# Edge message aggregation, top-one expert routing and expert feed-forward layers

A Trainium2 kernel in raw Bass, and a series of changes to it. Each change is traced through the code, then its result is given.

The kernel runs in phases, each an `nc.Block` with one program per engine and counting semaphores between the engines. The edge phase takes 1024 edges a step, gathers and normalises node rows, sums rows that share a target by matmul, and scatters the sums into `agg` with accumulating transfers. The routing phase adds `agg` to `x`, normalises, computes gate logits in `ps_L` and expert ranks in `ps_R`, and sends a record for each token into `slots`. The expert phase reads those records unit by unit and runs two matrix layers with weights split into high and low parts. Many buffers are rings indexed by step, and a slot is reused after a wait on the count that its last reader raises.

## The inputs

The reference program's inputs, by name, type and shape:

~~~text
x: float32 [50000, 256]
src: int32 [25000]
dst: int32 [25000]
edge_weight: float32 [25000]
L0_ffn_gate_w: float32 [256, 8]
L0_ffn_gate_b: float32 [8]
L0_ffn_w1: float32 [8, 256, 1024]
L0_ffn_b1: float32 [8, 1024]
L0_ffn_w2: float32 [8, 1024, 256]
L0_ffn_b2: float32 [8, 256]
~~~

## The kernel

This version passes the check below. Parts that the changes do not touch are left out, as marked.

~~~python
import math
from contextlib import ExitStack
import concourse.bass as bass
from concourse import mybir
ALU = mybir.AluOpType
ACT = mybir.ActivationFunctionType
AX = mybir.AxisListType
F32 = mybir.dt.float32
F32R = mybir.dt.float32r
F16 = mybir.dt.float16
I32 = mybir.dt.int32
U8 = mybir.dt.uint8
P = 128
G = 8
STEP = G * P
EPS = 1e-5
CAPACITY_FACTOR = 1.25
FLAG = float(1 << 20)
MEAN, RSTD, TOKEN, LOGIT = 0, 1, 2, 3
RING = 8
AGGS = 4
class Count:
    def __init__(self, base):
        self.base, self.n = base, 0
    def inc(self):
        self.n += 1
        return 1
    def now(self):
        return self.base + self.n
HOLD = 12
INPUTS = 6
def steps(eng, total, unroll, body):
    for r in range(unroll):
        body(0, r)
    with eng.Fori(1, total // unroll) as i:
        for r in range(unroll):
            body(i, r)
    for r in range(total % unroll):
        body(total // unroll, r)
def edge_and_constants(nc, ctx, t):
    x, src, dst, weight = t["x"], t["src"], t["dst"], t["weight"]
    agg = t["agg"]
    N, D = x.shape
    M = src.shape[0]
    S = -(-M // STEP)
    LAST = S - 1
    REPEATED = S * STEP - M
    assert REPEATED < STEP and LAST % HOLD == 0
    def base_of(i, r):
        return M - STEP if (isinstance(i, int) and HOLD * i + r == LAST) else i * (HOLD * STEP) + r * STEP
    def sb(name, shape, dt):
        return ctx.enter_context(nc.sbuf_tensor(name, shape, dt))
    def sem(name):
        return ctx.enter_context(nc.semaphore(name))
    zeros = sb("zeros16", [P, 16 * D], F16)
    src_row = sb("src_row", [P, INPUTS, STEP], I32)
    src_col = sb("src_col", [P, INPUTS, G], I32)
    dst_col = sb("dst_col", [P, HOLD, G], I32)
    w_col = sb("w_col", [P, INPUTS, G], F32)
    w16 = sb("w16", [P, 2, G], F16)
    w32 = sb("w32", [P, 2, G], F32)
    srcf = sb("srcf", [P, 2, G], F32)
    rows = sb("rows", [P, INPUTS, G, D], F32)
    same = sb("same", [P, 2, G, STEP], F16)
    earlier = sb("earlier", [P, 2, G, P], F16)
    stats = sb("e_stats", [P, G, 6], F32)
# ... lines 67 to 71 left out
    norm16 = sb("norm16", [P, 2, G, D], F16)
    sums = sb("sums", [P, HOLD, G, D], F16)
    spare_i = sb("spare_i", [P, G], I32)
    spare = sb("spare", [P, G], F32)
    shift = sb("shift", [P, G], F32)
    target = sb("target", [P, HOLD, G], I32)
    ones, before, ident, eps = t["ones"], t["before"], t["ident"], t["eps"]
    ps_sum = ctx.enter_context(nc.psum_tensor("ps_sum", [P, G, D], F32))
    ps_cnt = ctx.enter_context(nc.psum_tensor("ps_cnt", [P, 512], F32))
# ... lines 81 to 83 left out
    agg_zeroed = sem("agg_zeroed")
    dst_loaded = [sem(f"dst_loaded{r}") for r in range(HOLD)]
    idx_loaded = [sem(f"idx_loaded{r}") for r in range(INPUTS)]
    gathered = [sem(f"gathered{r}") for r in range(INPUTS)]
    added = [sem(f"added{r}") for r in range(HOLD)]
    masks_ready = sem("masks_ready")
    stats_ready = sem("e_stats_ready")
# ... lines 91 to 99 left out
    BANKS = G * D // 512
    PER_BANK = G // BANKS
    turn = lambda i, r: (HOLD // INPUTS) * i + r // INPUTS
    row_view = lambda ap: ap.rearrange("(p c) -> p c", c=G)
    agg_v = agg.rearrange("(p b r) d -> b p (r d)", p=P, r=16)
    ZEROS = agg_v.shape[0]
    assert S // HOLD >= 2
    with nc.Block() as block:
        @block.sync
        def _(sp):
            def zero(count):
                for _ in range(count):
                    b = next(parts, None)
                    if b is not None:
                        sp.dma_start(agg_v[b], zeros[:]).then_inc(agg_zeroed, 16)
            def load(i, r):
                s, h = HOLD * i + r, r % INPUTS
                b = base_of(i, r)
                if not (isinstance(i, int) and INPUTS <= s < HOLD):
                    sp.dma_start(dst_col[:, r, :], row_view(dst[bass.ds(b, STEP)])).then_inc(dst_loaded[r], 16)
                if not (isinstance(i, int) and s < INPUTS):
                    sp.wait_ge(edge_done, s + 1 - INPUTS)
                sp.dma_start(src_col[:, h, :], row_view(src[bass.ds(b, STEP)])).then_inc(idx_loaded[h], 16)
                sp.dma_start(w_col[:, h, :], row_view(weight[bass.ds(b, STEP)])).then_inc(idx_loaded[h], 16)
                sp.dma_start(src_row[:, h, :], src[bass.ds(b, STEP)].partition_broadcast(P))\
                    .then_inc(idx_loaded[h], 16)
                if isinstance(i, int) and i == 0 and r >= INPUTS - 1:
                    if r == INPUTS - 1:
                        for q in range(INPUTS, HOLD):
                            sp.dma_start(dst_col[:, q, :], row_view(dst[q * STEP:(q + 1) * STEP]))\
                                .then_inc(dst_loaded[q], 16)
                        sp.wait_ge(set_up, 1)
                    zero(ZEROS - 4 * 3 if r == INPUTS - 1 else 3)
            parts = iter(range(ZEROS))
            steps(sp, S, HOLD, load)
            assert next(parts, None) is None
            w1, w2, raw = t["w1"], t["w2"], t["raw"]
            WF = raw.shape[1] // 2
            sp.dma_start(raw[:, 0:WF].rearrange("p (k f) -> p k f", k=w1.shape[1] // P),
                         w1[0].rearrange("(k p) f -> p k f", p=P)).then_inc(weights_loaded, 16)
            sp.dma_start(raw[:, WF:2 * WF].rearrange("p (k d) -> p k d", k=w2.shape[1] // P),
                         w2[0].rearrange("(k p) d -> p k d", p=P)).then_inc(weights_loaded, 16)
            sp.wait_ge(weights_loaded, 32)
        @block.gpsimd
        def _(pool):
            pool.memset(before[:], 1.0).then_inc(pool_set, 1)
            pool.memset(ident[:], 0.0).then_inc(pool_set, 1)
            pool.iota(spare_i[:], [[P, G]], base=N, channel_multiplier=1).then_inc(pool_set, 1)
            pool.wait_ge(pool_set, 3)
            pool.affine_select(out=before[:], in_=before[:], compare_op=ALU.is_gt, fill=0.0, base=0,
                               pattern=[[1, P]], channel_multiplier=-1).then_inc(pool_set, 1)
            pool.affine_select(out=ident[:], in_=ident[:], compare_op=ALU.not_equal, fill=1.0, base=0,
                               pattern=[[-1, P]], channel_multiplier=1).then_inc(pool_set, 1)
            def gather(s, c):
                r, h = s % HOLD, s % INPUTS
                if c == 0:
                    pool.wait_ge(dst_loaded[r], 16 * (s // HOLD + 1))
                    pool.nop(nofuse=True)
                    if s >= INPUTS:
                        pool.wait_ge(edge_done, s + 1 - INPUTS)
                        pool.nop(nofuse=True)
                pool.indirect_dma_start(
                    out=rows[:, h, c, :], out_offset=None, in_=x[:, :],
                    in_offset=bass.IndirectOffsetOnAxis(ap=dst_col[:, r, c:c + 1], axis=0),
                ).then_inc(gathered[h], 16)
            def scatter(s):
                r = s % HOLD
                pool.wait_ge(edge_done, s + 1)
                pool.wait_ge(sums_out, BANKS * (s + 1))
# ... lines 169 to 171 left out
                else:
                    pool.wait_ge(added[(s - 1) % HOLD], 16 * G * ((s - 1) // HOLD + 1))
                    pool.nop(nofuse=True)
                for c in range(G):
                    pool.indirect_dma_start(
                        out=agg[:, :], out_offset=bass.IndirectOffsetOnAxis(ap=target[:, r, c:c + 1], axis=0),
                        in_=sums[:, r, c, :], in_offset=None, compute_op=ALU.add,
                    ).then_inc(added[r], 16)
            HEAD = (INPUTS + 4) * G
            SPREAD = S * G - HEAD
# ... lines 182 to 189 left out
            for r in range(HOLD):
                pool.wait_ge(added[r], 16 * G * (S // HOLD + (r < S % HOLD)))
        @block.scalar
        def _(act):
            act.wait_ge(set_up, 2)
            def normalise(i, r):
                s, h, q = HOLD * i + r, r % 2, r % INPUTS
                act.wait_ge(stats_ready, s + 1)
                act.activation(std[:, h, :], mv[:, h, :, 1], ACT.Sqrt, bias=eps[:, 0:1]).then_inc(std_ready, 1)
                act.wait_ge(scale_ready, s + 1)
                if not (isinstance(i, int) and s < 2):
                    act.wait_ge(msg_ready, s - 1)
                for c in range(G):
                    last = act.activation(norm16[:, h, c, :], rows[:, q, c, :], ACT.Identity,
                                          bias=offset[:, h, c:c + 1], scale=rstd[:, h, c:c + 1])
                last.then_inc(norm_done, 1)
            def copy_sums(i, r):
                s = HOLD * i + r
                if not (isinstance(i, int) and i == 0):
                    act.wait_ge(added[r], 16 * G * i)
                for b in range(BANKS):
                    act.wait_ge(summed, BANKS * s + b + 1)
                    part = slice(b * PER_BANK, (b + 1) * PER_BANK)
                    act.activation(sums[:, r, part, :], ps_sum[:, part, :], ACT.Copy).then_inc(sums_out, 1)
            def body(i, r):
                normalise(i, r)
                if not (isinstance(i, int) and HOLD * i + r == 0):
                    copy_sums(*((i, r - 1) if r else (i - 1, HOLD - 1)))
            steps(act, S, HOLD, body)
            copy_sums(S // HOLD, LAST % HOLD)
        @block.vector
        def _(v):
# ... lines 222 to 227 left out
            SET, PER = 1, 6
# ... lines 229 to 285 left out
        def _(pe):
            def body(i, r):
                s, h = HOLD * i + r, r % 2
                seen = lambda b, c: same[:, h, b, :].rearrange("j (p a) -> j a p", a=G)[:, c, :]
                pe.wait_ge(masks_ready, s + 1)
                if not (isinstance(i, int) and s == 0):
                    pe.wait_ge(edge_done, s)
                for c in range(G):
                    for b in range(c):
                        pe.matmul(ps_cnt[:, c:c + 1], seen(b, c), ones[:, 0:1], start=(b == 0), stop=False)
                    last = pe.matmul(ps_cnt[:, c:c + 1], earlier[:, h, c, :], ones[:, 0:1],
                                     start=(c == 0), stop=True)
                last.then_inc(counted, 1)
                pe.wait_ge(msg_ready, s + 1)
                for k in range(BANKS):
                    if not (isinstance(i, int) and s == 0):
                        pe.wait_ge(sums_out, BANKS * (s - 1) + k + 1)
                    for c in range(k * PER_BANK, (k + 1) * PER_BANK):
                        for b in range(G):
                            last = pe.matmul(ps_sum[:, c, :], seen(b, c), msg[:, h, b, :],
                                             start=(b == 0), stop=(b == G - 1))
                    last.then_inc(summed, 1)
            steps(pe, S, HOLD, body)
def route_tokens(nc, ctx, t):
    x, agg, slots, out = t["x"], t["agg"], t["slots"], t["out"]
    gate_w, gate_b = t["gate_w"], t["gate_b"]
    N, D = x.shape
    E = gate_w.shape[1]
    KD = D // P
    W = slots.shape[1]
    C, QUEUE, UNIT, UMAX = t["C"], t["QUEUE"], t["UNIT"], t["UMAX"]
    S = -(-N // STEP)
    LAST = S - 1
    REPEATED = S * STEP - N
    assert LAST % RING == 0 and RING % AGGS == 0 and S // RING >= 3
    def base_of(i, r):
        s = RING * i + r
        return N - STEP if (isinstance(i, int) and s == LAST) else i * (RING * STEP) + r * STEP
    def next_of(i, r):
        return (i, r + 1) if r + 1 < RING else (i + 1, 0)
    def before_of(i, r, back):
        return (i, r - back) if r >= back else (i - 1, r - back + RING)
    def sb(name, shape, dt):
        return ctx.enter_context(nc.sbuf_tensor(name, shape, dt))
    def sem(name):
        return ctx.enter_context(nc.semaphore(name))
# ... lines 332 to 335 left out
    hT = sb("hT", [P, G * KD, P], F32)
    gw = sb("gw", [P, KD, E], F32)
    b1, b1c, blank = t["b1"], t["b1c"], t["blank"]
    B1 = b1c.shape[1]
    BLANK = blank.shape[1] * P
    b1r = sb("b1r", [B1, P], F32)
    gb = sb("gb", [P, E], F32)
    ident16 = sb("ident16", [P, P], F16)
    stats = sb("t_stats", [P, G, 6], F32)
# ... lines 345 to 357 left out
    top = sb("top", [P, G], F32)
    best = sb("best", [P, 2, G], F32)
    hot = sb("hot", [P, 2, G, E], F16)
    place = sb("place", [P, 2, G + 1, E], F32)
    own = sb("own", [P, G, E], F32)
    where = sb("where", [P, G], F32)
    full = sb("full", [P, G], F32)
    slot_i = sb("slot_i", [P, RING, G], I32)
    ones, before, ident, eps = t["ones"], t["before"], t["ident"], t["eps"]
    ps_A = ctx.enter_context(nc.psum_tensor("ps_A", [P, G, D], F32))
    ps_T = ctx.enter_context(nc.psum_tensor("ps_T", [P, 2, 4, P], F32))
    ps_L = ctx.enter_context(nc.psum_tensor("ps_L", [P, 512], F32))
    ps_R = ctx.enter_context(nc.psum_tensor("ps_R", [P, 512], F32))
    logits = ps_L[:, 0:G * E].rearrange("p (g e) -> p g e", g=G)
    ranks = ps_R[:, 0:(G + 1) * E].rearrange("p (g e) -> p g e", g=G + 1)
    bound_i = sb("bound_i", [1, E, UMAX], I32)
    filled = sb("filled", [1, E], F32)
    queued = sb("queued", [1, E], F32)
    over = sb("over", [1, E, UMAX], F32)
    beyond = sb("beyond", [1, E, UMAX], F32)
    count = sb("count", [1, E], F32)
    wholes = sb("wholes", [1, E], F32)
    halves = sb("halves", [1, E], F32)
    begin = sb("begin", [1, E + 1], F32)
    offset = sb("offset", [1, E], F32)
    half_at = sb("half_at", [1, E], F32)
    first_unit, first_row, first_blank = t["first_unit"], t["first_row"], t["first_blank"]
    half_unit, half_row = t["half_unit"], t["half_row"]
    consts = sem("t_consts")
    b1_turned = sem("b1_turned")
    b1_ready = sem("b1_ready")
    blank_set = sem("blank_set")
    counts_ready = sem("counts_ready")
    blanked = sem("blanked")
    split = sem("t_split")
    pool_set = sem("t_pool_set")
# ... lines 394 to 406 left out
    hot_ready = sem("hot_ready")
    ranked = sem("ranked")
    slot_ready = sem("slot_ready")
    out_written = [sem(f"out_written{r}") for r in range(RING)]
    sent = [sem(f"sent{r}") for r in range(RING)]
    step = sem("t_step")
    scaled = sem("t_scaled")
    chosen = sem("t_chosen")
    placed = sem("t_placed")
    BANKS = G * KD * P // 512
    PER_BANK = G * KD // BANKS
    LEAD = 3
    with nc.Block() as block:
        @block.sync
        def _(sp):
            def load(i, r):
                s = RING * i + r
                b = base_of(i, r)
                if not (isinstance(i, int) and s < AGGS):
                    sp.wait_ge(agg_up, s + 1 - AGGS)
                    sp.nop(nofuse=True)
                sp.dma_start(at[:, r % AGGS], agg[bass.ds(b, STEP), :].rearrange("(p g) d -> p g d", g=G))\
                    .then_inc(agg_loaded[r % AGGS], 16)
                if not (isinstance(i, int) and i == 0):
                    sp.wait_ge(out_written[r], 16 * i)
                    sp.nop(nofuse=True)
                    sp.wait_ge(h_ready, BANKS * (s + 1 - RING))
                    sp.nop(nofuse=True)
                sp.dma_start(x1[:, r], x[bass.ds(b, STEP), :].rearrange("(p g) d -> p g d", g=G))\
                    .then_inc(x_loaded[r], 16)
            def store(i, r):
                sp.wait_ge(x1_ready, RING * i + r + 1)
                sp.nop(nofuse=True)
                sp.dma_start(out[bass.ds(base_of(i, r), STEP), :].rearrange("(p g) d -> p g d", g=G), x1[:, r])\
                    .then_inc(out_written[r], 16)
            def body(i, r):
                if not (isinstance(i, int) and RING * i + r < LEAD):
                    store(*before_of(i, r, LEAD))
                load(i, r)
                if isinstance(i, int) and RING * i + r == 0:
                    sp.dma_start(gw[:], gate_w.rearrange("(k p) e -> p k e", p=P)).then_inc(consts, 16)
                    sp.dma_start(gb[:], gate_b.partition_broadcast(P)).then_inc(consts, 16)
                    sp.dma_start(b1r[:], b1.rearrange("e (k p) -> (e k) p", p=P)).then_inc(consts, 16)
            steps(sp, S, RING, body)
            n = S // RING
            for back in range(LEAD - 1, 0, -1):
                store(*before_of(n, 0, back))
            sp.wait_ge(out_written[RING - 1], 16 * n)
            store(n, 0)
            for r in range(RING):
                sp.wait_ge(out_written[r], 16 * (n + (r == 0)))
            sp.wait_ge(counts_ready, 1)
            sp.wait_ge(blank_set, 2)
            for e in range(E):
                row = sp.value_load(first_blank[0:1, e:e + 1], min_val=0, max_val=E * QUEUE - BLANK)
                sp.dma_start(slots[bass.ds(row, BLANK), :].rearrange("(p s) w -> p s w", p=P), blank[:])\
                    .then_inc(blanked, 16)
            sp.wait_ge(blanked, 16 * E)
        @block.gpsimd
        def _(pool):
            pool.iota(token_i[:], [[1, G]], base=0, channel_multiplier=G).then_inc(pool_set, 1)
            pool.iota(expert_i[:], [[1, E]], base=0, channel_multiplier=0).then_inc(pool_set, 1)
            pool.iota(bound_i[:], [[0, E], [UNIT, UMAX]], base=0, channel_multiplier=0).then_inc(pool_set, 1)
            pool.memset(fresh[:], 1.0).then_inc(pool_set, 1)
            pool.memset(upto[:], 1.0).then_inc(pool_set, 1)
            pool.wait_ge(pool_set, 5)
            pool.affine_select(out=fresh[:], in_=fresh[:], compare_op=ALU.is_ge, fill=0.0, base=-REPEATED,
                               pattern=[[1, G]], channel_multiplier=G).then_inc(pool_set, 1)
            pool.affine_select(out=upto[:], in_=upto[:], compare_op=ALU.is_ge, fill=0.0, base=0,
                               pattern=[[1, P]], channel_multiplier=-1).then_inc(pool_set, 1)
            raw, whi, wlo = t["raw"], t["whi"], t["wlo"]
            PIECE = 512
            parts = [slice(c, c + PIECE) for c in range(0, raw.shape[1], PIECE)]
            for part in parts:
                last = pool.tensor_copy(whi[:, 0, part], raw[:, part])
            last.then_inc(split, 1)
            pool.wait_ge(split, 1)
            for part in parts:
                last = pool.tensor_tensor(wlo[:, 0, part], raw[:, part], whi[:, 0, part].bitcast(F32), ALU.subtract)
            last.then_inc(split, 1)
            def body(i, r):
                s = RING * i + r
                pool.wait_ge(slot_ready, s + 1)
                pool.wait_ge(token_next, s + 1)
                pool.nop(nofuse=True)
                for g in range(G):
                    pool.indirect_dma_start(
                        out=slots[:, :], out_offset=bass.IndirectOffsetOnAxis(ap=slot_i[:, r, g:g + 1], axis=0),
                        in_=rec[:, r, g, :], in_offset=None, bounds_check=E * QUEUE - 1, oob_is_err=False,
                    ).then_inc(sent[r], 16)
            steps(pool, S, RING, body)
            for r in range(RING):
                pool.wait_ge(sent[r], 16 * G * (S // RING + (r < S % RING)))
# ... lines 500 to 519 left out
            def body(i, r):
                s = RING * i + r
                q = r % 2
                number(i, r)
                act.wait_ge(norm_ready, s + 1)
                if not (isinstance(i, int) and s < 2):
                    act.wait_ge(turned, BANKS * (s - 1))
                act.nop(nofuse=True)
                def normalise(k):
                    for g in range(k * G // BANKS, (k + 1) * G // BANKS):
                        last = act.activation(h[:, q, g, :], x1[:, r, g, :], ACT.Identity,
                                              bias=shift[:, q, g:g + 1], scale=rec[:, r, g, RSTD:RSTD + 1])
                    last.then_inc(h_ready, 1)
                def copy(k):
                    if k == 0 and not (isinstance(i, int) and s < 1):
                        act.wait_ge(gated, s)
                    act.wait_ge(turned, BANKS * s + k + 1)
                    part = slice(k * PER_BANK, (k + 1) * PER_BANK)
                    act.activation(hT[:, part, :], ps_T[:, k % 2], ACT.Copy).then_inc(hT_ready, 1)
                normalise(0)
                normalise(1)
                if not (isinstance(i, int) and s == LAST):
                    deviation(*next_of(i, r))
                copy(0)
                normalise(2)
                copy(1)
                normalise(3)
                copy(2)
                copy(3)
# ... lines 549 to 551 left out
        def _(pe):
            def aggregate(i, r):
                s = RING * i + r
                pe.wait_ge(agg_loaded[r % AGGS], 16 * ((RING // AGGS) * i + r // AGGS + 1))
                if not (isinstance(i, int) and s == 0):
                    pe.wait_ge(x1_ready, s)
                for g in range(G):
                    last = pe.matmul(ps_A[:, g, :], ident16[:], at[:, r % AGGS, g, :], start=True, stop=True)
                last.then_inc(agg_up, 1)
            def rank(i, r):
                s = RING * i + r
                q = r % 2
                pe.wait_ge(hot_ready, s + 1)
                if not (isinstance(i, int) and s < 1):
                    pe.wait_ge(slot_ready, s)
                for g in range(G):
                    pe.matmul(ranks[:, 0:g + 1, :], before[:],
                              hot[:, q, g, :].unsqueeze(1).broadcast_to([P, g + 1, E]),
                              start=(g == 0), stop=False, skip_group_check=True)
                for g in range(G - 1):
                    pe.matmul(ranks[:, g + 1:G, :], upto[:],
                              hot[:, q, g, :].unsqueeze(1).broadcast_to([P, G - 1 - g, E]),
                              start=False, stop=False, skip_group_check=True)
                for g in range(G):
                    last = pe.matmul(ranks[:, G, :], ones[:], hot[:, q, g, :],
                                     start=False, stop=(g == G - 1), skip_group_check=True)
                last.then_inc(ranked, 1)
            def gate(i, r, k):
                s = RING * i + r
                q = r % 2
                pe.wait_ge(hT_ready, BANKS * s + k + 1)
                if k == 0:
                    if not (isinstance(i, int) and s < 1):
                        pe.wait_ge(hot_ready, s)
                    pe.matmul(logits, ident[:], gb[:].unsqueeze(1).broadcast_to([P, G, E]),
                              start=True, stop=False, skip_group_check=True)
                for g in range(k * G // BANKS, (k + 1) * G // BANKS):
                    for kd in range(KD):
                        last = pe.matmul(logits[:, g, :], hT[:, g * KD + kd, :], gw[:, kd, :],
                                         start=False, stop=(kd == KD - 1), skip_group_check=True)
                if k == BANKS - 1:
                    last.then_inc(gated, 1)
            def turn(i, r, k):
                s = RING * i + r
                q = r % 2
                pe.wait_ge(h_ready, BANKS * s + k + 1)
                if not (isinstance(i, int) and s < 1 and k < 2):
                    pe.wait_ge(hT_ready, BANKS * s + k - 1)
                for n in range(PER_BANK):
                    g, kd = divmod(k * PER_BANK + n, KD)
                    last = pe.transpose(ps_T[:, k % 2, n, :], h[:, q, g, kd * P:(kd + 1) * P], ident[:])
                last.then_inc(turned, 1)
            def body(i, r):
                s = RING * i + r
                turn(i, r, 0)
                turn(i, r, 1)
                if isinstance(i, int) and s == 0:
                    aggregate(0, 2)
                else:
                    rank(*before_of(i, r, 1))
                gate(i, r, 0)
                turn(i, r, 2)
                gate(i, r, 1)
                turn(i, r, 3)
                gate(i, r, 2)
                if not (isinstance(i, int) and s > LAST - 3):
                    aggregate(*((i, r + 3) if r + 3 < RING else (i + 1, r + 3 - RING)))
                gate(i, r, 3)
            pe.wait_ge(vector_set, 1)
            aggregate(0, 0)
            pe.wait_ge(consts, 48)
            pe.transpose(ps_L[:, 0:B1], b1r[:], ident[0:B1, 0:B1]).then_inc(b1_turned, 1)
            aggregate(0, 1)
            pe.wait_ge(b1_ready, 1)
            n = S // RING
            for r in range(RING):
                body(0, r)
            with pe.Fori(1, n - 1) as i:
                for r in range(RING):
                    body(i, r)
# ... lines 632 to 636 left out
        def _(v):
            v.tensor_copy(ident16[:], ident[:])
            v.memset(stride[:], float(STEP))
            v.memset(repeat[:], -float(REPEATED))
            v.memset(place[:, 1, G, :], 0.0)
# ... lines 642 to 647 left out
            v.tensor_copy(token[:, 0, :], token_i[:]).then_inc(vector_set, 1)
            v.memset(blank[:], 0.0).then_inc(blank_set, 1)
            v.wait_ge(blank_set, 1)
            v.memset(blank[:, :, TOKEN:TOKEN + 1].bitcast(I32), 1 << 20).then_inc(blank_set, 1)
            SET = 2
            def add(i, r):
# ... lines 654 to 731 left out
            def body(i, r):
                s = RING * i + r
                two_on = (i, r + 2) if r + 2 < RING else (i + 1, r + 2 - RING)
                if not (isinstance(i, int) and s < 1):
                    choice(*before_of(i, r, 1))
                if isinstance(i, int) and s == 1:
                    slot(0, 0)
                if not (isinstance(i, int) and s > LAST - 2):
                    add(*two_on)
                    statistics(*two_on)
                if not (isinstance(i, int) and s < 2):
                    slot(*before_of(i, r, 1))
                if not (isinstance(i, int) and s == LAST):
                    scales(*next_of(i, r))
            add(0, 0)
            statistics(0, 0)
            v.wait_ge(b1_turned, 1)
            v.tensor_copy(b1c[:], ps_L[:, 0:B1]).then_inc(b1_ready, 1)
            scales(0, 0)
            add(0, 1)
# ... lines 752 to 767 left out
            v.scalar_tensor_tensor(out=filled[:], in0=expert[0:1, :], scalar=float(QUEUE), in1=queued[:],
                                   op0=ALU.mult, op1=ALU.add)
            v.tensor_tensor(over[:], queued[:].unsqueeze(2).broadcast_to([1, E, UMAX]), bound_i[:], ALU.is_gt)\
                .then_inc(step, n.inc())
            v.wait_ge(step, n.now())
            v.tensor_reduce(count[:], over[:], AX.X, ALU.add).then_inc(step, n.inc())
            v.tensor_scalar(queued[:], queued[:], -float(UNIT // 2), None, ALU.add).then_inc(step, n.inc())
            v.wait_ge(step, n.now())
            v.tensor_tensor(beyond[:], queued[:].unsqueeze(2).broadcast_to([1, E, UMAX]), bound_i[:], ALU.is_gt)\
                .then_inc(step, n.inc())
            v.tensor_scalar(wholes[:], count[:], -1.0, 1.0, ALU.add, ALU.max).then_inc(step, n.inc())
# ... lines 779 to 794 left out
            v.wait_ge(step, n.now())
            v.scalar_tensor_tensor(out=offset[:], in0=begin[:, 0:E], scalar=-float(UNIT), in1=offset[:],
                                   op0=ALU.mult, op1=ALU.add).then_inc(step, n.inc())
            v.wait_ge(step, n.now())
            v.scalar_tensor_tensor(out=half_at[:], in0=wholes[:], scalar=float(UNIT // 2), in1=offset[:],
                                   op0=ALU.mult, op1=ALU.add).then_inc(step, n.inc())
            v.wait_ge(step, n.now())
# ... lines 802 to 804 left out
            v.tensor_copy(first_row[:], offset[:])
            v.tensor_copy(first_blank[:], filled[:]).then_inc(counts_ready, 1)
def run_experts(nc, ctx, t):
    slots, out = t["slots"], t["out"]
    w1, w2, b2 = t["w1"], t["w2"], t["b2"]
    first_unit, first_row = t["first_unit"], t["first_row"]
    half_unit, half_row = t["half_unit"], t["half_row"]
    E, D, F = w1.shape
    N = out.shape[0]
    W = slots.shape[1]
    QUEUE, UNIT, UMAX = t["QUEUE"], t["UNIT"], t["UMAX"]
    KD, KF = D // P, F // P
    SUB = UNIT // P
    WF = KD * F
    assert KF * D == WF and E >= 6 and E % 2 == 0
    HUGE = 1e4
    LEAD, KEEP = 3, 4
    def sb(name, shape, dt):
        return ctx.enter_context(nc.sbuf_tensor(name, shape, dt))
    def sem(name):
        return ctx.enter_context(nc.semaphore(name))
    raw, whi, wlo = t["raw"], t["whi"], t["wlo"]
    b1c = t["b1c"]
    b1e = sb("b1e", [P, KF], F32)
    b2b = sb("b2b", [P, E, D], F32)
    b2e = sb("b2e", [P, D], F32)
    rec = sb("u_rec", [P, SUB, W], F32)
    own = sb("own_rec", [P, KEEP, SUB, W], F32)
    scales = sb("scales", [P, SUB, 2], F32)
    x1 = sb("u_x1", [P, SUB, D], F32)
    keep = sb("keep", [P, KEEP, SUB, D], F32)
    token = sb("u_token", [P, SUB], I32)
    hn = sb("hn", [P, SUB, D], F32)
    xhi = sb("xhi", [P, KD, UNIT], F32R)
    xlo = sb("xlo", [P, KD, UNIT], F32R)
    hm = sb("hm", [P, KF, UNIT], F32)
    hhi = sb("hhi", [P, KF, UNIT], F32R)
    hlo = sb("hlo", [P, KF, UNIT], F32R)
    ex = sb("ex", [P, SUB, E], F32)
    total = sb("total", [P, SUB], F32)
    prob = sb("prob", [P, SUB], F32)
    y = sb("y", [P, SUB, D], F32)
    low = sb("low", [P, SUB, D], F32)
    finite = sb("finite", [P, SUB, D], U8)
    yo = sb("yo", [P, SUB, D], F32)
    ident = t["ident"]
    ps_T = ctx.enter_context(nc.psum_tensor("u_T", [P, KD, UNIT], F32))
    ps_H = ctx.enter_context(nc.psum_tensor("u_H", [P, 2, UNIT], F32))
    ps_Y = ctx.enter_context(nc.psum_tensor("u_Y", [P, SUB, 512], F32))
    b2_loaded = sem("b2_loaded")
    x1_clear = sem("x1_clear")
    b1_own = sem("b1_own")
    b2_own = sem("b2_own")
    raw_loaded = sem("raw_loaded")
    split = sem("split")
    rec_loaded = sem("rec_loaded")
    gathered = sem("u_gathered")
    y_sent = sem("y_sent")
    y_clear = sem("y_clear")
    hn_ready = sem("hn_ready")
    ex_ready = sem("ex_ready")
    prob_ready = sem("prob_ready")
    turned = sem("u_turned")
    xhi_ready = sem("xhi_ready")
    x_ready = sem("x_ready")
    first_done = sem("first_done")
# ... lines 871 to 879 left out
    SEED = dict(y_clear=1, kept=1, prob_ready=1, hid_ready=KF, y_read=1, y_ready=KEEP,
# ... lines 881 to 883 left out
    def experts(eng, body):
        def one(e, buf):
            begin = eng.value_load(first_unit[0:1, bass.ds(e, 1)], min_val=0, max_val=(E - 1) * (UMAX + 1))
            end = eng.value_load(first_unit[0:1, bass.ds(e + 1, 1)], min_val=1, max_val=E * (UMAX + 1))
            body(e, buf, begin, end)
        one(0, 0)
# ... lines 890 to 894 left out
    def units(eng, e, begin, end, unit):
        half = eng.value_load(half_unit[0:1, bass.ds(e, 1)], min_val=1, max_val=E * (UMAX + 1))
        with eng.Fori(begin, half) as u:
            unit(u, SUB)
        with eng.Fori(half, end) as u:
            unit(u, SUB // 2)
    with nc.Block() as block:
        @block.sync
        def _(sp):
            def load(u, row):
                sp.dma_start(rec[:], slots[bass.ds(row, UNIT), :].rearrange("(s p) w -> p s w", p=P))\
                    .then_inc(rec_loaded, 16)
            def expert(e, buf, begin, end):
                at = sp.value_load(first_row[0:1, bass.ds(e, 1)], min_val=0, max_val=E * QUEUE - UNIT)
                def unit(u, row):
                    sp.wait_ge(kept, u + SEED["kept"])
                    sp.nop(nofuse=True)
                    load(u, row.with_bounds(min_val=0, max_val=E * QUEUE - UNIT))
                    sp.wait_ge(rec_loaded, 16 * (u + 1))
                    sp.nop(nofuse=True)
                half = sp.value_load(half_unit[0:1, bass.ds(e, 1)], min_val=1, max_val=E * (UMAX + 1))
                half_at = sp.value_load(half_row[0:1, bass.ds(e, 1)], min_val=0, max_val=E * QUEUE - UNIT)
                with sp.Fori(begin, half) as u:
                    unit(u, u * UNIT + at)
                with sp.Fori(half, end) as u:
                    unit(u, u * (UNIT // 2) + half_at)
            experts(sp, expert)
            last_unit = sp.value_load(first_unit[0:1, E:E + 1], min_val=E, max_val=E * (UMAX + 1))
            for extra in range(LEAD):
                sp.wait_ge(kept, last_unit + (extra + SEED["kept"]))
                sp.nop(nofuse=True)
                load(last_unit + extra, 0)
                sp.wait_ge(rec_loaded, 16 * (last_unit + (extra + 1)))
                sp.nop(nofuse=True)
        @block.gpsimd
        def _(pool):
            def load_weights(e):
                pool.dma_start(raw[:, 0:WF].rearrange("p (k f) -> p k f", k=KD),
                               w1[bass.ds(e, 1)].rearrange("o (k p) f -> (o p) k f", p=P)).then_inc(raw_loaded, 16)
                pool.dma_start(raw[:, WF:2 * WF].rearrange("p (k d) -> p k d", k=KF),
                               w2[bass.ds(e, 1)].rearrange("o (k p) d -> (o p) k d", p=P)).then_inc(raw_loaded, 16)
            PIECE = 512
            parts = [slice(c, c + PIECE) for c in range(0, 2 * WF, PIECE)]
# ... lines 938 to 991 left out
        def _(act):
            act.sem_inc(kept, SEED["kept"])
            act.dma_start(b2b[:], b2.partition_broadcast(P)).then_inc(b2_loaded, 16)
            act.activation(ex[:, 0, 0:1], t["eps"][:, 0:1], ACT.Exp)
            def hold(u):
                act.wait_ge(gathered, 16 * SUB * (u + 1))
                if not isinstance(u, int):
                    act.wait_ge(y_ready, u + (1 - KEEP + SEED["y_ready"]))
                    act.nop(nofuse=True)
                act.activation(own[:, u % KEEP], rec[:], ACT.Copy)
                act.activation(keep[:, u % KEEP], x1[:], ACT.Copy).then_inc(kept, 1)
            def upper(u):
                act.wait_ge(turned, u + 1)
                act.activation(xhi[:], ps_T[:], ACT.Copy).then_inc(xhi_ready, 1)
            def expert(e, buf, begin, end):
                act.activation(b1e[:], b1c[:, bass.ds(e * KF, KF)], ACT.Copy).then_inc(b1_own, 1)
                act.wait_ge(b1_own, e + 1)
                act.nop(nofuse=True)
                def unit(u, subs):
                    cols = slice(0, subs * P)
                    act.wait_ge(kept, u + 1 + SEED["kept"])
                    act.wait_ge(prob_ready, u + SEED["prob_ready"])
                    act.nop(nofuse=True)
                    act.activation(ex[:], own[:, u % KEEP, :, LOGIT:LOGIT + E], ACT.Exp).then_inc(ex_ready, 1)
                    for f in range(KF):
                        act.wait_ge(first_done, KF * u + (f + 1))
                        act.wait_ge(hid_ready, KF * u + (f + 1 - KF + SEED["hid_ready"]))
                        act.activation(hm[:, f, cols], ps_H[:, f % 2, cols], ACT.Relu, bias=b1e[:, f:f + 1])\
                            .then_inc(relu_done, 1)
                        act.wait_ge(relu_done, KF * u + (f + 1))
                        act.activation(hhi[:, f, cols], hm[:, f, cols], ACT.Copy).then_inc(hhi_ready, 1)
                    upper(u + 1)
                    hold(u + 2)
                units(act, e, begin, end, unit)
            hold(0)
            upper(0)
            experts(act, expert)
        @block.vector
        def _(v):
# ... lines 1031 to 1033 left out
            PER = 6
# ... lines 1035 to 1046 left out
            def lower(u):
                v.wait_ge(xhi_ready, u + 1)
                v.tensor_tensor(xlo[:], ps_T[:], xhi[:].bitcast(F32), ALU.subtract).then_inc(x_ready, 1)
            def expert(e, buf, begin, end):
                v.tensor_copy(b2e[:], b2b[:, bass.ds(e, 1), :].rearrange("p o d -> p (o d)")).then_inc(b2_own, 1)
                v.wait_ge(b2_own, e + 1)
                v.nop(nofuse=True)
# ... lines 1054 to 1139 left out
def build_program(nc, x, src, dst, edge_weight, gate_w, gate_b, w1, b1, w2, b2, out):
    N, D = x.shape
    E = gate_w.shape[1]
    C = max(1, math.ceil(CAPACITY_FACTOR * N / E))
    UNIT = 4 * P
    UMAX = -(-C // UNIT)
    QUEUE = (UMAX + 1) * UNIT
    W = LOGIT + E
    AGG = -(-(N + STEP) // (16 * P)) * (16 * P)
    t = dict(x=x, src=src, dst=dst, weight=edge_weight, gate_w=gate_w, gate_b=gate_b, w1=w1, b1=b1,
             w2=w2, b2=b2, out=out, C=C, QUEUE=QUEUE, UNIT=UNIT, UMAX=UMAX)
    t["agg"] = nc.dram_tensor("agg", (AGG, D), F16, kind="Internal").ap()
    t["slots"] = nc.dram_tensor("slots", (E * QUEUE, W), F32, kind="Internal").ap()
    with ExitStack() as outer:
        t["ident"] = outer.enter_context(nc.sbuf_tensor("ident", [P, P], F32))
        t["before"] = outer.enter_context(nc.sbuf_tensor("before", [P, P], F16))
        t["ones"] = outer.enter_context(nc.sbuf_tensor("ones", [P, P], F16))
        t["eps"] = outer.enter_context(nc.sbuf_tensor("eps", [P, 1], F32))
        for name, n in (("first_unit", E + 1), ("first_row", E), ("first_blank", E),
                        ("half_unit", E), ("half_row", E)):
            t[name] = outer.enter_context(nc.sbuf_tensor(name, [1, n], I32))
        WF = w1.shape[1] * w1.shape[2] // P
        t["raw"] = outer.enter_context(nc.sbuf_tensor("raw", [P, 2 * WF], F32))
        t["blank"] = outer.enter_context(nc.sbuf_tensor("blank", [P, (UNIT + UNIT // 2) // P, W], F32))
        t["b1c"] = outer.enter_context(nc.sbuf_tensor("b1c", [P, w1.shape[0] * w1.shape[2] // P], F32))
        with ExitStack() as ctx:
            edge_and_constants(nc, ctx, t)
        t["whi"] = outer.enter_context(nc.sbuf_tensor("whi", [P, 2, 2 * WF], F32R))
        t["wlo"] = outer.enter_context(nc.sbuf_tensor("wlo", [P, 2, 2 * WF], F32R))
# ... lines 1169 to 1171 left out
_INS = ["x", "src", "dst", "edge_weight", "L0_ffn_gate_w", "L0_ffn_gate_b", "L0_ffn_w1", "L0_ffn_b1",
        "L0_ffn_w2", "L0_ffn_b2"]
def kernel(**inputs):
# ... lines 1175 to 1180 left out
    for name in _INS:
        a = _np.ascontiguousarray(inputs[name])
        arrays[f"in_{name}"] = a
        args.append(nc.dram_tensor(f"in_{name}", a.shape, _mybir.dt.from_np(a.dtype), kind="ExternalInput").ap())
    out = nc.dram_tensor("out_x", inputs["x"].shape, _mybir.dt.float32, kind="ExternalOutput").ap()
# ... lines 1186 to 1189 left out
~~~

## The check

Each version is built for the chip and then run in the instruction-level simulator with its race detector on. The run must end, and the outputs must be finite and agree with the reference within bounds. A version can fail by a data race (a PSUM bank conflict among them), a semaphore race, a deadlock, NaN or inf, wrong values, a read of memory that it has not written, or a refusal by the build. The simulator fills memory that was never written with NaN and refuses most reads of bytes that still belong to an earlier tile.

## Change 1, to the kernel above

~~~diff
--- before.py
+++ after.py
@@ -419,6 +419,9 @@
     with nc.Block() as block:
         @block.sync
         def _(sp):
+            sp.dma_start(gw[:], gate_w.rearrange("(k p) e -> p k e", p=P)).then_inc(consts, 16)
+            sp.dma_start(gb[:], gate_b.partition_broadcast(P)).then_inc(consts, 16)
+            sp.dma_start(b1r[:], b1.rearrange("e (k p) -> (e k) p", p=P)).then_inc(consts, 16)
             def load(i, r):
                 s = RING * i + r
                 b = base_of(i, r)
@@ -443,10 +446,6 @@
                 if not (isinstance(i, int) and RING * i + r < LEAD):
                     store(*before_of(i, r, LEAD))
                 load(i, r)
-                if isinstance(i, int) and RING * i + r == 0:
-                    sp.dma_start(gw[:], gate_w.rearrange("(k p) e -> p k e", p=P)).then_inc(consts, 16)
-                    sp.dma_start(gb[:], gate_b.partition_broadcast(P)).then_inc(consts, 16)
-                    sp.dma_start(b1r[:], b1.rearrange("e (k p) -> (e k) p", p=P)).then_inc(consts, 16)
             steps(sp, S, RING, body)
             n = S // RING
             for back in range(LEAD - 1, 0, -1):
~~~

The change moves the loads of `gw`, `gb` and `b1r` in `route_tokens` from after the first `load` to the head of the sync program. Two things are to be checked: whether the bytes of `gw`, `gb` and `b1r` are free of earlier accesses when the block opens, and whether every wait on `consts` still implies that all three loads have landed.

Each of `gw`, `gb` and `b1r` is written by one transfer, which used to stand behind `load(0, 0)`. In that call `s < AGGS` skips the wait on `agg_up`, and `i == 0` skips the waits on `out_written` and `h_ready`. In front stood only two `sp.dma_start` calls, into slot 0 of `at` and of `x1`, and no wait. A transfer issued behind another is not ordered behind its completion. The head of the program therefore has the same events ordered before it as the old place had, namely whatever precedes the opening of the block, and the destinations are just as free there.

The body issued the three loads once, under `RING * i + r == 0`, and the head issues them once. They add 3 × 16 = 48 to `consts`, and two of them reach only 32. `pe.wait_ge(consts, 48)` therefore passes only with all three landed. The transpose of `b1r` and the reads of `gw` and `gb` in `gate` follow that wait in the tensor program. `aggregate(0, 0)`, issued before it, reads `ident16` and `at`.

Verdict: it passes the check.

Result: the version passed the check.

## Change 2, to the kernel above

~~~diff
--- before.py
+++ after.py
@@ -370,6 +370,8 @@
     ps_R = ctx.enter_context(nc.psum_tensor("ps_R", [P, 512], F32))
     logits = ps_L[:, 0:G * E].rearrange("p (g e) -> p g e", g=G)
     ranks = ps_R[:, 0:(G + 1) * E].rearrange("p (g e) -> p g e", g=G + 1)
+    unread = ps_L[:, P:4 * P].rearrange("p (n c) -> p n c", n=3)
+    FILL = 4
     bound_i = sb("bound_i", [1, E, UMAX], I32)
     filled = sb("filled", [1, E], F32)
     queued = sb("queued", [1, E], F32)
@@ -591,6 +593,10 @@
                                          start=False, stop=(kd == KD - 1), skip_group_check=True)
                 if k == BANKS - 1:
                     last.then_inc(gated, 1)
+            def fill():
+                for _ in range(FILL):
+                    pe.matmul(unread, ones[:], before[:].unsqueeze(1).broadcast_to([P, 3, P]),
+                              start=False, stop=True, skip_group_check=True)
             def turn(i, r, k):
                 s = RING * i + r
                 q = r % 2
@@ -609,10 +615,13 @@
                     aggregate(0, 2)
                 else:
                     rank(*before_of(i, r, 1))
+                    fill()
                 gate(i, r, 0)
                 turn(i, r, 2)
                 gate(i, r, 1)
                 turn(i, r, 3)
+                if not (isinstance(i, int) and s == 0):
+                    fill()
                 gate(i, r, 2)
                 if not (isinstance(i, int) and s > LAST - 3):
                     aggregate(*((i, r + 3) if r + 3 < RING else (i + 1, r + 3 - RING)))
~~~

The change adds a helper, `fill`, that issues four extra matmuls into columns `P` to `4 * P` of `ps_L`, after `rank` and again before `gate(i, r, 2)`, from step 1 on. Two things are to be checked: whether the wait on `hot_ready` in `rank` puts every vector read of `logits` before the `fill` that follows, and whether `fill` leaves the open sums in `logits` intact.

In step s, `rank(*before_of(i, r, 1))` handles step s - 1, so its `pe.wait_ge(hot_ready, s + 1)` asks for the count s. `gate(i, r, 0)` asks for the same count with `pe.wait_ge(hot_ready, s)` before its `start=True` matmul overwrites `logits`. That count is how the vector engine gives the logits of step s - 1 back. The first `fill` stands after it. The vector copy from `ps_L[:, 0:B1]` raises `b1_ready`, which is waited for before the loop. Both calls of `fill` precede the last matmul of `gate(i, r, 3)`, which raises `gated`, and matmuls complete in program order, so no `fill` is still writing when that count rises.

`logits` takes 8 * E columns and `unread` starts at column 128, so they are disjoint for E up to 16. `fill` uses `start=False`, which clears no written-bits: the open sums in `logits` keep both bits and data. `gate(i, r, 0)` clears the whole bank in every step, so the next `fill` overwrites columns 128 to 511 and then adds to its own values.

Verdict: it passes the check.

Result: the version passed the check.

## Change 3, on top of change 2

~~~diff
--- before.py
+++ after.py
@@ -27,8 +27,8 @@
         return 1
     def now(self):
         return self.base + self.n
-HOLD = 12
-INPUTS = 6
+HOLD = 8
+INPUTS = 4
 def steps(eng, total, unroll, body):
     for r in range(unroll):
         body(0, r)
@@ -115,8 +115,7 @@
             def load(i, r):
                 s, h = HOLD * i + r, r % INPUTS
                 b = base_of(i, r)
-                if not (isinstance(i, int) and INPUTS <= s < HOLD):
-                    sp.dma_start(dst_col[:, r, :], row_view(dst[bass.ds(b, STEP)])).then_inc(dst_loaded[r], 16)
+                sp.dma_start(dst_col[:, r, :], row_view(dst[bass.ds(b, STEP)])).then_inc(dst_loaded[r], 16)
                 if not (isinstance(i, int) and s < INPUTS):
                     sp.wait_ge(edge_done, s + 1 - INPUTS)
                 sp.dma_start(src_col[:, h, :], row_view(src[bass.ds(b, STEP)])).then_inc(idx_loaded[h], 16)
~~~

The change sets `HOLD` to 8 and `INPUTS` to 4, and makes `load` issue its `dst_col` transfer at every step. Two things are to be checked: whether each `dst_col` slot is written once per use, so that the waits of `gather` on `dst_loaded` cover every write, and whether the eight slots of `sums` and `target` are reused only after the `scatter` that reads them is complete.

With `INPUTS` at 4, the branch `if r == INPUTS - 1:` runs in `load(0, 3)`. Its loop `for q in range(INPUTS, HOLD):` still issues transfers into `dst_col` slots 4 to 7, each adding 16 to `dst_loaded[q]`. `load(0, 4)` now issues its own transfer into slot 4, unconditionally. Between the two the sync program waits on `set_up`, not on `dst_loaded[4]`. The Trainium skill, in "DMA: Bandwidth & Descriptors", states that two transfers on one queue are not ordered in their writes, so slot 4 has two unordered writers for one use.

Both carry the same words of `dst`, so this first overlap changes no byte on a chip. The counts do harm later: `dst_loaded[4]` reaches 32 in the first round, so `gather` of step 12, which waits for 32, can pass before its own indices land. The double write in step 4 is met first.

A slot of `sums` is refilled behind `act.wait_ge(added[r], 16 * G * i)`, 128 for each earlier scatter. `target` is read by the transfers that raise this count. The race is on `dst_col`.

Verdict: it fails with a data race.

Result: the version failed with a data race.

~~~text
RaceCondition: Single-core race (core 0)
WRITE(dst_col) without proper synchronization with prior op WRITE(dst_col) that updates dst_loaded4 to 16, but this WRITE only waited on dst_loaded4 >= 0. Both are SDMA packets (numbered per (queue, engine) ring, over the whole run, in the order their producers registered them): prior is packets on HWDGE queue of SP (qSPDynamicHW) engines 0,1,2,3,4,5,6,7,8,9,10,11,12,13,14,15 (#16 on engine 0); current is packets on HWDGE queue of SP (qSPDynamicHW) engines 0,1,2,3,4,5,6,7,8,9,10,11,12,13,14,15 (#33 on engine 0): same ring (engine 0), but no packet from #16 up to (not including) #33 carries DMB [cut]
[cut]
~~~
